# Moving the low-part split of the node features (XS) from the Vector engine to GpSimd

A Trainium2 kernel in raw Bass, reviewed for correctness before it was run.

## The reference

~~~python
import numpy as np
import jax
import jax.numpy as jnp
def _softmax(x, axis=-1):
    return jax.nn.softmax(x, axis=axis)
def _gelu(x):
    return jax.nn.gelu(x, approximate=True)
def _silu(x):
    return jax.nn.silu(x)
def _sigmoid(x):
    return jax.nn.sigmoid(x)
def _layernorm(x, axis=-1, eps=1e-05):
    m = jnp.mean(x, axis=axis, keepdims=True)
    v = jnp.var(x, axis=axis, keepdims=True)
    return (x - m) / jnp.sqrt(v + eps)
def _scatter_add(tgt, idx, src, axis=0):
    return tgt.at[idx].add(src)
def _segment_sum(src, seg, n):
    return jax.ops.segment_sum(src, seg, n)
kernel_name = 'mk_gnn_resnorm_d4_gnn_r32_a75adf'
def setup_inputs(seed: int=0):
    np.random.seed(seed)
    _w = jnp.asarray
    def _rec_inputs():
        import jax
        import jax.numpy as jnp
        _gk = jax.random.key(seed)
        x = -6.415e-05 + 1 * jax.random.normal(jax.random.fold_in(_gk, 1), (625, 512), jnp.float32)
        src = jax.random.randint(jax.random.fold_in(_gk, 2), (10000,), 0, 625, jnp.int32)
        dst = jnp.minimum((625 * jax.random.uniform(jax.random.fold_in(_gk, 3), (10000,)) ** 2.0).astype(jnp.int32), 19999)
        _o = jnp.argsort(dst, stable=True)
        src = src[_o]
        dst = dst[_o]
        edge_type_3 = jax.random.randint(jax.random.fold_in(_gk, 13), (10000,), 0, 3, jnp.int32)
        edge_weight1 = -0.00598325 + 0.997157 * jax.random.normal(jax.random.fold_in(_gk, 14), (10000, 1), jnp.float32)
        node_type_3 = jax.random.randint(jax.random.fold_in(_gk, 15), (625,), 0, 3, jnp.int32)
        return (x, src, dst, edge_type_3, edge_weight1, node_type_3)
    x, src, dst, edge_type_3, edge_weight1, node_type_3 = _rec_inputs()
    def _L0_gnn_setup():
        import jax, jax.numpy as jnp
        import numpy as np
        N_NODES = 625
        N_EDGES = 150000
        D_IN = 512
        D_OUT = 512
        N_REL = 3
        N_NT = 3
        key = jax.random.key(seed)
        ks = jax.random.split(key, 8)
        x = jax.random.normal(ks[0], (N_NODES, D_IN), dtype=jnp.float32)
        W_rel = jax.random.normal(ks[1], (N_REL, D_IN, D_OUT), dtype=jnp.float32) * 0.02
        b_rel = jnp.zeros((N_REL, D_OUT), dtype=jnp.float32)
        W_self = jax.random.normal(ks[2], (N_NT, D_IN, D_OUT), dtype=jnp.float32) * 0.02
        b_self = jnp.zeros((N_NT, D_OUT), dtype=jnp.float32)
        edge_src = jax.random.randint(ks[3], (N_EDGES,), 0, N_NODES, dtype=jnp.int32)
        edge_dst = jax.random.randint(ks[4], (N_EDGES,), 0, N_NODES, dtype=jnp.int32)
        edge_type = jax.random.randint(ks[5], (N_EDGES,), 0, N_REL, dtype=jnp.int32)
        node_type = jax.random.randint(ks[6], (N_NODES,), 0, N_NT, dtype=jnp.int32)
        return {'x': x, 'W_rel': W_rel, 'b_rel': b_rel, 'W_self': W_self, 'b_self': b_self, 'edge_src': edge_src, 'edge_dst': edge_dst, 'edge_type': edge_type, 'node_type': node_type}
    _L0_gnn_all = _L0_gnn_setup()
    _L0_gnn_in = {k: v for k, v in _L0_gnn_all.items() if k in ('W_rel', 'b_rel', 'W_self', 'b_self')}
    del _L0_gnn_all
    def _L1_gnn_setup():
        import jax, jax.numpy as jnp
        import numpy as np
        N_NODES = 3125
        N_EDGES = 25600
        D = 512
        L = 3
        LN_EPS = 1e-05
        key = jax.random.key(seed)
        ks = jax.random.split(key, 8)
        x = jax.random.normal(ks[0], (N_NODES, D), dtype=jnp.float32)
        edge_index = jax.random.randint(ks[1], (2, N_EDGES), 0, N_NODES, dtype=jnp.int32)
        scale = 1.0 / np.sqrt(D)
        W_l = jax.random.normal(ks[2], (L, D, D), dtype=jnp.float32) * scale
        W_r = jax.random.normal(ks[3], (L, D, D), dtype=jnp.float32) * scale
        b = jax.random.normal(ks[4], (L, D), dtype=jnp.float32) * 0.01
        ln_g = jnp.ones((L, D), dtype=jnp.float32)
        ln_b = jnp.zeros((L, D), dtype=jnp.float32)
        return {'x': x, 'edge_index': edge_index, 'W_l': W_l, 'W_r': W_r, 'b': b, 'ln_g': ln_g, 'ln_b': ln_b}
    _L1_gnn_all = _L1_gnn_setup()
    _L1_gnn_in = {k: v for k, v in _L1_gnn_all.items() if k in ('W_l', 'W_r', 'b', 'ln_g', 'ln_b')}
    del _L1_gnn_all
    def _L2_gnn_setup():
        import jax, jax.numpy as jnp
        import numpy as np
        N, D, E, L = (625, 512, 5000, 4)
        BN_EPS = 1e-05
        def _gine_layer(x, src, dst, edge_attr, eps, We, be, W1, b1, gamma, beta, W2, b2):
            e = edge_attr @ We + be
            m = jax.nn.relu(x[src] + e)
            agg = jax.ops.segment_sum(m, dst, num_segments=x.shape[0])
            h = ((1.0 + eps) * x + agg) @ W1 + b1
            mu = jnp.mean(h, axis=0)
            var = jnp.mean(jnp.square(h - mu), axis=0)
            h = (h - mu) * jax.lax.rsqrt(var + BN_EPS) * gamma + beta
            h = jax.nn.relu(h)
            return jax.nn.relu(h @ W2 + b2)
        key = jax.random.key(seed)
        ks = jax.random.split(key, 10)
        x = jax.random.normal(ks[0], (N, D), dtype=jnp.float32)
        edge_index = jax.random.randint(ks[1], (2, E), 0, N, dtype=jnp.int64)
        edge_attr = jax.random.normal(ks[2], (E, 1), dtype=jnp.float32)
        s1 = 1.0 / np.sqrt(D)
        params = {'eps': jnp.zeros((L,), jnp.float32), 'We': jax.random.normal(ks[3], (L, 1, D), jnp.float32) * 1.0, 'be': jnp.zeros((L, D), jnp.float32), 'W1': jax.random.normal(ks[4], (L, D, D), jnp.float32) * s1, 'b1': jnp.zeros((L, D), jnp.float32), 'gamma': jnp.ones((L, D), jnp.float32), 'beta': jnp.zeros((L, D), jnp.float32), 'W2': jax.random.normal(ks[5], (L, D, D), jnp.float32) * s1, 'b2': jnp.zeros((L, D), jnp.float32)}
        return {'x': x, 'edge_index': edge_index, 'edge_attr': edge_attr, **params}
    _L2_gnn_all = _L2_gnn_setup()
    _L2_gnn_in = {k: v for k, v in _L2_gnn_all.items() if k in ('eps', 'We', 'be', 'W1', 'b1', 'gamma', 'beta', 'W2', 'b2')}
    del _L2_gnn_all
    def _L3_gnn_setup():
        import jax, jax.numpy as jnp
        import numpy as np
        N_NODES = 10000
        N_EDGES = 5000
        D_IN = 512
        D_OUT = 512
        key = jax.random.key(seed)
        k_x, k_e, k_wl, k_wr = jax.random.split(key, 4)
        x = jax.random.normal(k_x, (N_NODES, D_IN), dtype=jnp.float32)
        edge_index = jax.random.randint(k_e, (2, N_EDGES), 0, N_NODES, dtype=jnp.int64)
        scale = 1.0 / np.sqrt(D_IN)
        W_l = jax.random.normal(k_wl, (D_IN, D_OUT), dtype=jnp.float32) * scale
        W_r = jax.random.normal(k_wr, (D_IN, D_OUT), dtype=jnp.float32) * scale
        b = jnp.zeros((D_OUT,), dtype=jnp.float32)
        return {'x': x, 'edge_index': edge_index, 'W_l': W_l, 'W_r': W_r, 'b': b}
    _L3_gnn_all = _L3_gnn_setup()
    _L3_gnn_in = {k: v for k, v in _L3_gnn_all.items() if k in ('W_l', 'W_r', 'b')}
    del _L3_gnn_all
    return {'x': x, 'src': src, 'dst': dst, 'edge_type_3': edge_type_3, 'edge_weight1': edge_weight1, 'node_type_3': node_type_3, 'L0_gnn_W_rel': _L0_gnn_in['W_rel'], 'L0_gnn_b_rel': _L0_gnn_in['b_rel'], 'L0_gnn_W_self': _L0_gnn_in['W_self'], 'L0_gnn_b_self': _L0_gnn_in['b_self'], 'L1_gnn_W_l': _L1_gnn_in['W_l'], 'L1_gnn_W_r': _L1_gnn_in['W_r'], 'L1_gnn_b': _L1_gnn_in['b'], 'L1_gnn_ln_g': _L1_gnn_in['ln_g'], 'L1_gnn_ln_b': _L1_gnn_in['ln_b'], 'L2_gnn_eps': _L2_gnn_in['eps'], 'L2_gnn_We': _L2_gnn_in['We'], 'L2_gnn_be': _L2_gnn_in['be'], 'L2_gnn_W1': _L2_gnn_in['W1'], 'L2_gnn_b1': _L2_gnn_in['b1'], 'L2_gnn_gamma': _L2_gnn_in['gamma'], 'L2_gnn_beta': _L2_gnn_in['beta'], 'L2_gnn_W2': _L2_gnn_in['W2'], 'L2_gnn_b2': _L2_gnn_in['b2'], 'L3_gnn_W_l': _L3_gnn_in['W_l'], 'L3_gnn_W_r': _L3_gnn_in['W_r'], 'L3_gnn_b': _L3_gnn_in['b']}
def reference(x, src, dst, edge_type_3, edge_weight1, node_type_3, L0_gnn_W_rel, L0_gnn_b_rel, L0_gnn_W_self, L0_gnn_b_self, L1_gnn_W_l, L1_gnn_W_r, L1_gnn_b, L1_gnn_ln_g, L1_gnn_ln_b, L2_gnn_eps, L2_gnn_We, L2_gnn_be, L2_gnn_W1, L2_gnn_b1, L2_gnn_gamma, L2_gnn_beta, L2_gnn_W2, L2_gnn_b2, L3_gnn_W_l, L3_gnn_W_r, L3_gnn_b):
    import jax
    import jax.numpy as jnp
    def _L0_gnn_ref(x, W_rel, b_rel, W_self, b_self, edge_src, edge_dst, edge_type, node_type):
        import jax, jax.numpy as jnp
        import numpy as np
        N_NODES = 625
        N_EDGES = 150000
        D_IN = 512
        D_OUT = 512
        N_REL = 3
        N_NT = 3
        xr = jnp.einsum('nd,rde->rne', x, W_rel)
        msg = xr[edge_type, edge_src] + b_rel[edge_type]
        agg = jax.ops.segment_sum(msg, edge_dst, num_segments=N_NODES)
        xs = jnp.einsum('nd,tde->tne', x, W_self)
        h_self = xs[node_type, jnp.arange(N_NODES)] + b_self[node_type]
        return jax.nn.relu(h_self + agg)
    def _L1_gnn_ref(x, edge_index, W_l, W_r, b, ln_g, ln_b):
        import jax, jax.numpy as jnp
        import numpy as np
        N_NODES = 3125
        N_EDGES = 25600
        D = 512
        L = 3
        LN_EPS = 1e-05
        src = edge_index[0]
        tgt = edge_index[1]
        n = x.shape[0]
        cnt = jax.ops.segment_sum(jnp.ones((src.shape[0],), x.dtype), tgt, num_segments=n)
        inv_cnt = (1.0 / jnp.maximum(cnt, 1.0))[:, None]
        for i in range(W_l.shape[0]):
            x_in = x
            agg = jax.ops.segment_sum(x[src], tgt, num_segments=n) * inv_cnt
            h = agg @ W_l[i].T + x @ W_r[i].T + b[i]
            mu = jnp.mean(h, axis=-1, keepdims=True)
            var = jnp.mean(jnp.square(h - mu), axis=-1, keepdims=True)
            h = (h - mu) * jax.lax.rsqrt(var + LN_EPS) * ln_g[i] + ln_b[i]
            h = jax.nn.relu(h)
            x = h + x_in
        return x
    def _L2_gnn_ref(x, edge_index, edge_attr, eps, We, be, W1, b1, gamma, beta, W2, b2):
        import jax, jax.numpy as jnp
        import numpy as np
        N, D, E, L = (625, 512, 5000, 4)
        BN_EPS = 1e-05
        def _gine_layer(x, src, dst, edge_attr, eps, We, be, W1, b1, gamma, beta, W2, b2):
            e = edge_attr @ We + be
            m = jax.nn.relu(x[src] + e)
            agg = jax.ops.segment_sum(m, dst, num_segments=x.shape[0])
            h = ((1.0 + eps) * x + agg) @ W1 + b1
            mu = jnp.mean(h, axis=0)
            var = jnp.mean(jnp.square(h - mu), axis=0)
            h = (h - mu) * jax.lax.rsqrt(var + BN_EPS) * gamma + beta
            h = jax.nn.relu(h)
            return jax.nn.relu(h @ W2 + b2)
        src, dst = (edge_index[0], edge_index[1])
        for l in range(L):
            x = _gine_layer(x, src, dst, edge_attr, eps[l], We[l], be[l], W1[l], b1[l], gamma[l], beta[l], W2[l], b2[l])
        return x
    def _L3_gnn_ref(x, edge_index, W_l, W_r, b):
        import jax, jax.numpy as jnp
        import numpy as np
        N_NODES = 10000
        N_EDGES = 5000
        D_IN = 512
        D_OUT = 512
        src = edge_index[0]
        dst = edge_index[1]
        n = x.shape[0]
        msg = x[src]
        agg = jax.ops.segment_sum(msg, dst, num_segments=n)
        deg = jax.ops.segment_sum(jnp.ones((src.shape[0],), x.dtype), dst, num_segments=n)
        mean = agg / jnp.maximum(deg, 1.0)[:, None]
        h = mean @ W_l + b + x @ W_r
        return h * jax.nn.sigmoid(h)
    edge_index = jnp.stack([src, dst])
    x = _layernorm(x + _L0_gnn_ref(x, L0_gnn_W_rel, L0_gnn_b_rel, L0_gnn_W_self, L0_gnn_b_self, src, dst, edge_type_3, node_type_3), axis=-1)
    x = _layernorm(x + _L1_gnn_ref(x, edge_index, L1_gnn_W_l, L1_gnn_W_r, L1_gnn_b, L1_gnn_ln_g, L1_gnn_ln_b), axis=-1)
    x = _layernorm(x + _L2_gnn_ref(x, edge_index, edge_weight1, L2_gnn_eps, L2_gnn_We, L2_gnn_be, L2_gnn_W1, L2_gnn_b1, L2_gnn_gamma, L2_gnn_beta, L2_gnn_W2, L2_gnn_b2), axis=-1)
    x = _layernorm(x + _L3_gnn_ref(x, edge_index, L3_gnn_W_l, L3_gnn_W_r, L3_gnn_b), axis=-1)
    return x
_drawn_inputs = setup_inputs
def setup_inputs(seed=0):
    import zlib
    import numpy as np
    out = dict(_drawn_inputs(seed))
    spreads = {'L0_gnn_b_rel': (0.0, 0.1),
     'L0_gnn_b_self': (0.0, 0.1),
     'L1_gnn_ln_g': (1.0, 0.2),
     'L1_gnn_ln_b': (0.0, 0.1),
     'L2_gnn_eps': (0.0, 2.0),
     'L2_gnn_be': (0.0, 0.1),
     'L2_gnn_b1': (0.0, 2.0),
     'L2_gnn_gamma': (1.0, 0.2),
     'L2_gnn_beta': (0.0, 0.1),
     'L2_gnn_b2': (0.0, 0.1),
     'L3_gnn_b': (0.0, 0.1)}
    factors = {'L1_gnn_b': 8.0}
    for name, (base, spread) in spreads.items():
        noise = np.random.default_rng([zlib.crc32(name.encode()), seed]).standard_normal(out[name].shape)
        drawn = base * np.exp(spread * noise) if base else spread * noise
        out[name] = jnp.asarray(drawn.astype(out[name].dtype))
    for name, factor in factors.items():
        out[name] = (out[name] * factor).astype(out[name].dtype)
    return out
~~~

## The kernel before

This version passed the check below.

Parts that the change does not touch are left out, as marked.

~~~python
from contextlib import ExitStack
import numpy as np
import concourse.bass as bass
from concourse import mybir
ALU = mybir.AluOpType
ACT = mybir.ActivationFunctionType
AX_X = mybir.AxisListType.X
F32 = mybir.dt.float32
F16 = mybir.dt.float16
BF16 = mybir.dt.bfloat16
F32R = mybir.dt.float32r
I32 = mybir.dt.int32
P = 128
N = 625
D = 512
E = 10000
NT = -(-N // P)
NP = NT * P
LAST = N - (NT - 1) * P
KT = D // P
HALF = NP // 2
EP = 125
EC = E // EP
RING = 12
GRP = 4
TE = -(-((E - NT) // P + NT) // RING) * RING
PASSES = TE // RING
PACK = 6
BITS = 3
BASE = 1 << BITS
OR = 6
ZR = 4
RECW = 5
HJOBS = ((0, 0), (1, 0), (0, 1), (1, 1), (2, 0), (2, 1), (3, 0), (3, 1))
HBANKS = (0, 1, 2, 3, 4, 7, 5, 6)
HI, LO = 0, 1
THREE = ((HI, HI), (HI, LO), (LO, HI))
LN_EPS = 1e-5
NREL = 3
TRJOBS = NT + 2
NL1 = 3
NL2 = 4
class Chain:
# ... lines 44 to 55 left out
def build(nc, x, src, dst, etype, ew, ntype, weights, b_rel, b_self, b1_l1, ln_g, ln_b,
          eps, we, be, cols, b2, b3, out):
    rec_d = nc.dram_tensor("edge_records", (P * TE, 4), I32).ap()
    xr_d = nc.dram_tensor("rel_rows", (NREL * NP, D), F32).ap()
    xg_d = nc.dram_tensor("gine_rows", (NP, D), F32).ap()
    with ExitStack() as ctx:
        def sb(name, shape, dt=F32):
            return ctx.enter_context(nc.sbuf_tensor(name, shape, dt))
        def sem(name):
            return ctx.enter_context(nc.semaphore(name))
        B = sb("block_in", [P, NT, D])
        X = sb("x_cur", [P, NT, D])
        H = sb("work", [P, NT, D])
        XT = sb("xT", [P, 2, KT, NP], F32R)
        GT = sb("gT", [P, 2, KT, NP], F32R)
        HR = H[:, :, :].rearrange("p t d -> p (t d)").rearrange("p (k n) -> p k n", k=KT)
        AT = sb("adjT", [P, 2, NT, NP], F32R)
        AN = X
        AN_tail = sb("adj_tail", [P, NT, P])
        W = [sb(f"w{i}", [P, 2, KT, D], F32R) for i in range(2)]
        ROW = [sb(f"row{i}", [P, D]) for i in range(6)]
        Z = sb("edge_rows", [P, ZR, D])
        assert ZR == KT
        WS = [sb("w_stage", [P, KT, D]), Z]
        S = [sb(f"onehot_dst{i}", [P, P]) for i in range(ZR)]
        SB = [sb(f"onehot_dst_b{i}", [P, P], BF16) for i in range(OR)]
        OS = [sb(f"onehot_src{i}", [P, NP], BF16) for i in range(OR)]
        RS = sb("records", [P, TE, 4], I32)
# ... lines 84 to 89 left out
        REC = sb("rec_sb", [EP, EC, RECW], I32)
        PAD = RS
# ... lines 92 to 121 left out
        with ExitStack() as ring:
            G = [ring.enter_context(nc.sbuf_tensor(f"gathered{i}", [P, D], F32)) for i in range(RING)]
        XS = sb("x_parts", [P, 2, NT, D], F32R)
        ps = ctx.enter_context(nc.psum_tensor("ps", [P, 8, D], F32))
# ... lines 126 to 143 left out
        w_split = sem("w_split")
        xs_hi = sem("xs_hi")
        xs_made = sem("xs_made")
        row_in = [sem(f"row{i}_in") for i in range(6)]
        dve = sem("dve_chain")
# ... lines 149 to 155 left out
        sp_step = sem("sp_step")
        pool_step = sem("pool_step")
        rec_in = sem("rec_in")
        rec_ok = sem("rec_ok")
# ... lines 160 to 208 left out
        def _(sp):
# ... lines 210 to 248 left out
            for j in (6, 7):
                sp.wait_ge(w_split, j - 1)
                w_load(j)
            with sp.Fori(0, NL1) as l:
                sp.wait_ge(x_made, l * NT + NT)
                sp.sem_inc(sp_step, 1)
                for i, r in ((0, b1_l1), (1, ln_g), (2, ln_b)):
                    sp.dma_start(ROW[i][:, :], r[bass.ds(l, 1), :].broadcast_to([P, D])).then_inc(row_in[i], 16)
                for j in (0, 1):
                    sp.wait_ge(w_split, 2 * l + 7 + j)
                    sp.sem_inc(sp_step, 1)
                    w_load_of(l, 8 + j)
            row_load(3, we[0:1, :])
            row_load(4, be[0:1, :])
            with sp.Fori(0, NL2) as l:
                for n in range(NT):
                    sp.wait_ge(xp_made, l * NT + n + 1)
# ... lines 266 to 268 left out
                sp.wait_ge(we_ok, l + 1)
                sp.sem_inc(sp_step, 1)
                sp.dma_start(ROW[3][:, :], we[bass.ds(l + 1, 1), :].broadcast_to([P, D])).then_inc(row_in[3], 16)
                sp.wait_ge(w_split, 2 * l + 13)
                sp.sem_inc(sp_step, 1)
                w_load_of(l, 14)
                sp.wait_ge(acc_done, l * NT + 2 * NT)
                sp.sem_inc(sp_step, 1)
                w_load_of(l, 15)
            row_load(0, b3)
            for n in range(NT):
                sp.wait_ge(o_made, n + 1)
                rows = P if n < NT - 1 else LAST
                sp.dma_start(out[n * P:n * P + rows, :], H[0:rows, n, :]).then_inc(o_out, 16)
            sp.wait_ge(o_out, 16 * NT)
            sp.wait_ge(row_in[3], 16 * (NL2 + 2))
            sp.wait_ge(row_in[4], 16 * (NL2 + 2))
        @block.gpsimd
        def _(gp):
            gp.memset(tri[:, :], 1.0).then_inc(tri0, 1)
            gp.memset(ident[:, :], 0.0).then_inc(tri0, 1)
            gp.memset(ones[:, :], 1.0).then_inc(consts, 1)
            gp.wait_ge(tri0, 2)
            gp.affine_select(out=tri[:, :], in_=tri[:, :], compare_op=ALU.is_gt, fill=0.0, base=0,
                             pattern=[[1, P]], channel_multiplier=-1).then_inc(consts, 1)
            gp.affine_select(out=ident[:, :], in_=ident[:, :], compare_op=ALU.not_equal, fill=1.0, base=0,
                             pattern=[[-1, P]], channel_multiplier=1).then_inc(consts, 1)
            gp.iota(iota_f[:, :], [[1, P]], base=0, channel_multiplier=0,
                    allow_small_or_imprecise_dtypes=True).then_inc(consts, 1)
            gp.iota(iota_h[:, :], [[1, NP]], base=0, channel_multiplier=0,
                    allow_small_or_imprecise_dtypes=True).then_inc(consts, 1)
            gp.iota(iota_t[:, :], [[1, TE]], base=0, channel_multiplier=0,
                    allow_small_or_imprecise_dtypes=True).then_inc(consts, 1)
            gp.wait_ge(pad_out, 16)
            gp.wait_ge(rec_made, 1)
            for c in range(EC):
                gp.indirect_dma_start(rec_d, bass.IndirectOffsetOnAxis(ap=REC[:, c, 4:5], axis=0),
                                      REC[:, c, 0:4], None).then_inc(scat, 16)
            def gather(table, column, used):
                for t in range(TE):
                    if t % GRP == 0:
                        gp.wait_ge(ring_free, used + t + GRP)
                        gp.sem_inc(pool_step, 1)
                    gp.indirect_dma_start(G[t % RING][:, :], None, table,
                                          bass.IndirectOffsetOnAxis(ap=RS[:, t, column:column + 1], axis=0))\
                        .then_inc(gath[t % RING], 16)
            gp.sem_inc(ring_free, RING)
            gp.wait_ge(rec_in, 16)
            gp.wait_ge(xr_out, 16 * NREL * NT)
            gather(xr_d, 1, 0)
            with gp.Fori(0, NL2) as l:
                gp.wait_ge(xg_out, (l + 1) * (16 * NT))
                gp.sem_inc(pool_step, 1)
                gather(xg_d, 0, l * TE + TE)
        @block.tensor
        def _(pe):
            def transposes(bank, rows, n=None):
                for k in range(KT):
                    mm = pe.transpose(ps[:, bank, k * P:(k + 1) * P], rows[:, k * P:(k + 1) * P], ident[:, :])
                mm.then_inc(tr_done, 1)
            def natural(bank, lt, w, n, first=True, last=True):
                for k in range(KT):
                    for a, b in THREE:
                        mm = pe.matmul(ps[:, bank, :], lt[:, a, k, n * P:(n + 1) * P], w[:, b, k, :],
                                       start=first and k == 0 and (a, b) == THREE[0],
                                       stop=last and k == KT - 1 and (a, b) == THREE[-1])
                return mm
            def zeros(bank, open_):
                return pe.matmul(ps[:, bank, :], zero[:, 0:P], zero[:, :], start=open_, stop=not open_)
            def buckets(i, k):
                word = pe.value_load(packed[0:1, bass.ds(i * (RING // PACK) + k // PACK, 1)],
                                     min_val=0, max_val=BASE ** PACK - 1)
                return [pe.snap((word >> (BITS * m)) & (BASE - 1), min_val=0, max_val=NT - 1) for m in range(PACK)]
            pe.wait_ge(consts, 6)
            pe.wait_ge(tot_made, 1)
            tot = run[:, :, EC - 1]
            pe.matmul(ps[:, 7, 0:NT], tri[:, :], tot, start=True, stop=True)
            pe.matmul(ps[:, 7, NT:2 * NT], ones[:, :], tot, start=True, stop=True).then_inc(pre_made, 1)
            pe.wait_ge(x_in, 16 * NT)
            for n in range(NT):
                transposes(n, B[:, n, :])
            pe.wait_ge(tr_out, NT)
            for q in range(2 * NREL * NT):
                j, n = divmod(q, NT)
                if n == 0:
                    pe.wait_ge(w_split, j + 1)
                if q == 2:
                    pe.wait_ge(pre_read, 1)
                if q >= 8:
                    pe.wait_ge(prod_out, q - 7)
                natural((5 + q) % 8, XT, W[j % 2], n).then_inc(prod_done, 1)
            pe.wait_ge(prod_out, 2 * NREL * NT)
            pe.wait_ge(bucket_made, 1)
            for b in range(7):
                zeros(b, True)
            with pe.Fori(0, PASSES) as i:
                for k in range(RING):
                    if k % PACK == 0:
# ... lines 367 to 377 left out
            for b in range(NT):
                pe.wait_ge(cnt_out, b + 1)
                zeros(b, True)
            with pe.Fori(0, PASSES) as i:
                for k in range(RING):
                    if k % PACK == 0:
# ... lines 384 to 405 left out
            def mean_layer(l, last_x, wcount):
# ... lines 407 to 409 left out
                for a in range(2 * KT):
# ... lines 411 to 415 left out
                    for n in range(NT):
                        if a == 0:
                            pe.wait_ge(xs_made, wcount["xs"] + n + 1)
                        for p, q in THREE:
                            mm = pe.matmul(ps[:, (5, 6, 7, 2, 3, 4, 0, 1)[a], 0:HALF],
                                           XS[:, p, n, f * P:(f + 1) * P],
                                           AT[:, q, n, hf * HALF:(hf + 1) * HALF],
                                           start=n == 0 and (p, q) == THREE[0],
# ... lines 424 to 426 left out
                for n in range(NT):
# ... lines 428 to 436 left out
                    natural((5, 6, 7, 0, 1)[n], GT, W[1], n, first=False).then_inc(prod_done, 1)
            with pe.Fori(0, NL1) as l:
                mean_layer(l, l * NT, {"tr": l * NT + NT, "agg": l * (2 * KT), "w": l * 2 + 6, "xs": l * NT})
            T2 = NT + NL1 * NT
            X2 = NT + NL1 * NT + NT
            with pe.Fori(0, NL2) as l:
                pe.wait_ge(x_made, l * NT + X2)
                for b in range(NT):
                    zeros(b, True)
                with pe.Fori(0, PASSES) as i:
                    for k in range(RING):
                        if k % PACK == 0:
# ... lines 449 to 478 left out
                for k in range(KT):
                    pe.wait_ge(ht_out, l * KT + k + 1)
                    for n in range(NT):
# ... lines 482 to 485 left out
                        if k == KT - 1:
                            mm.then_inc(prod_done, 1)
            mean_layer(NL1, X2 + NL2 * NT,
                       {"tr": T2 + NL2 * NT, "agg": NL1 * 2 * KT, "w": 20, "xs": NT + NL1 * NT})
        @block.scalar
        def _(act):
            def tr_evac(bank, to, n, count):
                act.wait_ge(tr_done, count)
                nc.scalar.copy(to[:, HI, :, n * P:(n + 1) * P],
                               ps[:, bank, :].rearrange("p (k m) -> p k m", k=KT)).then_inc(tr_hi, 1)
            def w_high(j, landed, done):
# ... lines 497 to 499 left out
                for k in range(KT):
                    ins = nc.scalar.copy(W[j % 2][:, HI, k, :], WS[j % 2][:, k, :])
                ins.then_inc(w_hi, 1)
            def x_high(n, count):
                act.wait_ge(x_made, count)
                nc.scalar.copy(XS[:, HI, n, :], X[:, n, :]).then_inc(xs_hi, 1)
            def root(count, n):
                act.wait_ge(ln_var, count)
                nc.scalar.activation(sd[:, n:n + 1], mv[:, n, 1:2], ACT.Sqrt, bias=epst[:, 0:1])\
                    .then_inc(ln_sd, 1)
# ... lines 510 to 525 left out
            def block_end(ln_before, x_before, parts, adj=False):
                for n in range(NT if not adj else TRJOBS):
                    if adj:
                        act.wait_ge(adj_tr, n + 1)
                        to, of = adj_part(HI, n)
                        nc.scalar.copy(to, of).then_inc(adj_hi, 1)
                    if n < NT:
# ... lines 533 to 539 left out
            def mean_layer(tr, agg, landed, done):
# ... lines 541 to 544 left out
                for a in range(2 * KT):
                    f, hf = divmod(a, 2)
                    act.wait_ge(agg_done, agg + a + 1)
                    nc.scalar.copy(GT[:, HI, f, hf * HALF:(hf + 1) * HALF],
                                   ps[:, (5, 6, 7, 2, 3, 4, 0, 1)[a], 0:HALF]).then_inc(agg_hi, 1)
            with act.Fori(0, NL1) as l:
                mean_layer(l * NT + NT, l * (2 * KT), l * 16 + 64, l * NT + 2 * NREL * NT)
                for n in range(NT):
                    root(l * NT + NT + n + 1, n)
                    x_high(n, l * NT + NT + n + 1)
            block_end(NT + NL1 * NT, NT + NL1 * NT, False)
            X2 = NT + NL1 * NT + NT
            T2 = NT + NL1 * NT
            with act.Fori(0, NL2) as l:
                act.wait_ge(row_in[3], l * 16 + 32)
                act.wait_ge(x_made, l * NT + X2)
                nc.scalar.copy(we_psum, ROW[3][:, :]).then_inc(we_ok, 1)
                w_high(0, l * 16 + 112, l * NT + (2 * NREL + NL1) * NT)
                w_high(1, l * 16 + 112, None)
                with act.Fori(0, PASSES) as i:
                    for k in range(RING):
                        act.wait_ge(ring_free, (l * PASSES + i + PASSES + 1) * RING + k + 1)
# ... lines 567 to 573 left out
                def h_high(o):
                    act.wait_ge(ht_norm, l * KT + o + 1)
                    nc.scalar.activation(XT[:, HI, o, :], HR[:, o, :], ACT.Relu).then_inc(ht_hi, 1)
                act.wait_ge(lcol_made, l + 1)
                for a, (o, hf) in enumerate(HJOBS):
# ... lines 579 to 585 left out
                for n in range(NT):
                    act.wait_ge(xp_made, l * NT + NT + n + 1)
                    nc.scalar.activation(X[:, n, :], X[:, n, :], ACT.Relu).then_inc(x_made, 1)
            block_end(NT + NL1 * NT + NT, X2 + NL2 * NT, True)
            mean_layer(T2 + NL2 * NT, NL1 * 2 * KT, 16 * 11, (2 * NREL + NL1 + NL2) * NT)
            for n in range(NT):
                act.wait_ge(sg_in, n + 1)
                nc.scalar.activation(X[:, n, :], H[:, n, :], ACT.Sigmoid).then_inc(sg_out, 1)
            for n in range(NT):
                root(NT + NL1 * NT + NT + NT + n + 1, n)
        @block.vector
        def _(v):
# ... lines 598 to 610 left out
            v.tensor_copy(REC[:, :, 0], e_src[:, :])
            link(v.tensor_copy(REC[:, :, 3].bitcast(F32), e_w[:, :]))
            v.scalar_tensor_tensor(out=REC[:, :, 1], in0=e_typ[:, :], scalar=float(NP), in1=e_src[:, :],
                                   op0=ALU.mult, op1=ALU.add)
            for b in range(NT):
                ins = v.tensor_scalar(oh[:, b, :], bk[:, :], float(b), None, ALU.is_equal)
            link(ins)
            for b in range(NT):
                ins = v.tensor_tensor_scan(run[:, b, :], oh[:, b, :], one80[:, :], 0.0, ALU.add, ALU.add)
            ins.then_inc(tot_made, 1)
            v.wait_ge(pre_made, 1)
            link(v.tensor_scalar(basei[:, :], ps[:, 7, NT:2 * NT], float(P - 1), None, ALU.add))
            link(v.tensor_scalar(basei[:, :], basei[:, :], 7, None, ALU.arith_shift_right))
            link(v.tensor_copy(base[:, 0, :], basei[:, :]))
            link(v.memset(base[:, 3, :], 0.0))
            link(v.tensor_tensor_scan(base[:, 1, :], base[:, 0, :], base[:, 3, :], 0.0, ALU.add, ALU.add))
            link(v.tensor_tensor(base[:, 2, :], base[:, 1, :], base[:, 0, :], ALU.subtract))
            link(v.tensor_scalar(base[:, 2, :], base[:, 2, :], float(P), -1.0, ALU.mult, ALU.add))
            ins = v.tensor_tensor(base[:, 3, :], base[:, 2, :], ps[:, 7, 0:NT], ALU.add)
            link(ins)
            v.sem_inc(pre_read, 1)
            for b in range(NT):
                ins = v.scalar_tensor_tensor(out=run[:, b, :], in0=run[:, b, :], scalar=base[0:EP, 3, b:b + 1],
                                             in1=oh[:, b, :], op0=ALU.add, op1=ALU.mult)
            link(ins)
            link(v.tensor_reduce(slot[:, :], run[:, :, :].rearrange("p b c -> p c b"), AX_X, ALU.add))
            link(v.tensor_copy(ti[:, :], slot[:, :]))
            v.tensor_scalar(ti2[:, :], ti[:, :], P - 1, None, ALU.bitwise_and)
            link(v.tensor_scalar(ti[:, :], ti[:, :], 7, None, ALU.arith_shift_right))
            v.scalar_tensor_tensor(out=REC[:, :, 4], in0=ti2[:, :], scalar=float(TE), in1=ti[:, :],
                                   op0=ALU.mult, op1=ALU.add).then_inc(rec_made, 1)
            def tr_low(bank, to, n, count):
                v.wait_ge(tr_hi, count)
                v.tensor_tensor(to[:, LO, :, n * P:(n + 1) * P], ps[:, bank, :].rearrange("p (k m) -> p k m", k=KT),
                                to[:, HI, :, n * P:(n + 1) * P].bitcast(F32), ALU.subtract).then_inc(tr_out, 1)
            def w_low(j, count):
                v.wait_ge(w_hi, count)
                v.tensor_tensor(W[j % 2][:, LO, :, :], WS[j % 2][:, :, :], W[j % 2][:, HI, :, :].bitcast(F32),
                                ALU.subtract).then_inc(w_split, 1)
            def x_low(n, count):
                v.wait_ge(xs_hi, count)
                v.tensor_tensor(XS[:, LO, n, :], X[:, n, :], XS[:, HI, n, :].bitcast(F32),
                                ALU.subtract).then_inc(xs_made, 1)
            for n in range(NT):
                tr_low(n, XT, n, n + 1)
            w_low(0, 1)
            v.wait_ge(consts, 6)
            link(v.tensor_scalar(tf[:, 0, :], iota_t[:, :], base[0:1, 1, 0:1], None, ALU.is_ge))
            for b in range(1, NT - 1):
                link(v.scalar_tensor_tensor(out=tf[:, b % 2, :], in0=iota_t[:, :], scalar=base[0:1, 1, b:b + 1],
                                            in1=tf[:, 1 - b % 2, :], op0=ALU.is_ge, op1=ALU.add))
            of_tile = tf[:, (NT - 2) % 2, :].rearrange("o (g m) -> o g m", m=PACK)
            word = tf[:, 1 - (NT - 2) % 2, 0:TE // PACK]
            link(v.tensor_copy(word, of_tile[:, :, 0]))
            for m in range(1, PACK):
                link(v.scalar_tensor_tensor(out=word, in0=of_tile[:, :, m], scalar=float(BASE ** m), in1=word,
                                            op0=ALU.mult, op1=ALU.add))
            v.tensor_copy(packed[:, :], word).then_inc(bucket_made, 1)
            v.wait_ge(small_in, 48)
            for t in range(NREL):
                ins = v.tensor_scalar(mask[:, t, :], nti[:, :], float(t), None, ALU.is_equal)
            link(v.tensor_scalar(eps1[:, :], eps1[:, :], 1.0, None, ALU.add))
            for t in range(NREL):
                v.wait_ge(row_in[3 + t], 16)
            for q in range(NREL * NT):
                r, n = divmod(q, NT)
                if n == 0:
                    w_low(r + 1, r + 2)
                v.wait_ge(prod_done, q + 1)
                v.wait_ge(row_in[r], 16)
                to = G[q][:, :] if q < RING else X[:, q - RING, :]
                v.tensor_tensor(to, ps[:, (5 + q) % 8, :], ROW[r][:, :], ALU.add).then_inc(prod_out, 1)
                if r == 0:
                    link(v.tensor_scalar(H[:, n, :], ROW[3][:, :], mask[:, 0, n:n + 1], None, ALU.mult))
                else:
                    link(v.scalar_tensor_tensor(out=H[:, n, :], in0=ROW[3 + r][:, :], scalar=mask[:, r, n:n + 1],
                                                in1=H[:, n, :], op0=ALU.mult, op1=ALU.add))
            for q in range(NREL * NT, 2 * NREL * NT):
                t, n = divmod(q - NREL * NT, NT)
                if n == 0 and t < NREL - 1:
                    w_low(NREL + t + 1, NREL + t + 2)
                v.wait_ge(prod_done, q + 1)
# ... lines 693 to 699 left out
            wt = RS[:, :, 3].bitcast(F32)
            v.sem_inc(oh_used, OR)
            with v.Fori(0, PASSES) as i:
                for k in range(RING):
                    v.wait_ge(oh_used, i * RING + k + 1)
                    v.tensor_scalar(SB[k % OR][:, :], iota_h[:, 0:P], dl[:, bass.ds(i * RING + k, 1)], None,
                                    ALU.is_equal)
                    v.tensor_scalar(OS[k % OR][:, :], iota_h[:, :], srcf[:, bass.ds(i * RING + k, 1)], None,
                                    ALU.is_equal).then_inc(oh_made, 1)
            v.wait_ge(cnt_out, 2 * NT)
            link(v.tensor_tensor(rstd[:, :], deg[:, 0, :], deg[:, 1, :], ALU.add))
            link(v.tensor_scalar(rstd[:, :], rstd[:, :], 1.0, None, ALU.max))
            v.reciprocal(rstd[:, :], rstd[:, :]).then_inc(deg_made, 1)
            def adj_low(a):
                v.wait_ge(adj_hi, a + 1)
                to, of = adj_part(LO, a)
                v.tensor_tensor(to, of, adj_part(HI, a)[0].bitcast(F32), ALU.subtract).then_inc(adj_out, 1)
            v.sem_inc(z_free, ZR)
            with v.Fori(0, PASSES) as i:
                for k in range(RING):
                    v.wait_ge(ring_free, i * RING + k + 1 + RING - ZR)
                    v.tensor_scalar(S[k % ZR][:, :], iota_f[:, :], dl[:, bass.ds(i * RING + k, 1)], None,
                                    ALU.is_equal).then_inc(s_made, 1)
            def stats(rows, n):
                link(v.bn_stats(st[:, n, 0, :], rows))
                v.sem_inc(dve_step, 1)
                v.bn_aggr(mv[:, n, :], st[:, n, 0, :]).then_inc(ln_var, 1)
            def normed(to, rows, n, ln_count):
                v.wait_ge(ln_sd, ln_count)
                link(v.reciprocal(rstd[:, n:n + 1], sd[:, n:n + 1]))
                return v.tensor_scalar(to, rows, mv[:, n, 0:1], rstd[:, n:n + 1], ALU.subtract, ALU.mult)
            for n in range(NT):
                v.wait_ge(acc_done, n + 1)
                link(v.tensor_tensor(H[:, n, :], ps[:, n, :], H[:, n, :], ALU.add))
                link(v.scalar_tensor_tensor(out=H[:, n, :], in0=H[:, n, :], scalar=0.0, in1=B[:, n, :],
                                            op0=ALU.max, op1=ALU.add))
                stats(H[:, n, :], n)
                adj_low(n)
            for n in range(NT):
                v.wait_ge(adj_tr, n + 1)
                normed(X[:, n, :], H[:, n, :], n, n + 1).then_inc(x_made, 1)
                if n < TRJOBS - NT:
                    adj_low(NT + n)
                if n:
                    x_low(n - 1, n)
            x_low(NT - 1, NT)
            def mean_parts(tr, agg, w):
                for n in range(NT):
                    tr_low((2 + n) % 5, XT, n, tr + n + 1)
                w_low(0, w + 1)
                w_low(1, w + 2)
                for a in range(2 * KT):
                    f, hf = divmod(a, 2)
                    v.wait_ge(agg_hi, agg + a + 1)
                    v.tensor_tensor(GT[:, LO, f, hf * HALF:(hf + 1) * HALF],
                                    ps[:, (5, 6, 7, 2, 3, 4, 0, 1)[a], 0:HALF],
                                    GT[:, HI, f, hf * HALF:(hf + 1) * HALF].bitcast(F32),
                                    ALU.subtract).then_inc(agg_out, 1)
            def block_end(ln_before):
                for n in range(NT):
                    link(v.tensor_tensor(H[:, n, :], X[:, n, :], B[:, n, :], ALU.add))
                    stats(H[:, n, :], n)
                for n in range(NT):
                    normed(X[:, n, :], H[:, n, :], n, ln_before + n + 1).then_inc(x_made, 1)
            v.wait_ge(b_made, NT)
            PER1 = 6 * NT
            with v.Fori(0, NL1) as l:
                chain.enter(l * PER1)
                mean_parts(l * NT + NT, l * (2 * KT), l * 2 + 6)
                for n in range(NT):
                    v.wait_ge(prod_done, l * NT + 2 * NREL * NT + n + 1)
                    if n == 0:
                        for i in range(3):
                            v.wait_ge(row_in[i], l * 16 + 32)
                    link(v.tensor_tensor(H[:, n, :], ps[:, (5, 6, 7, 0, 1)[n], :], ROW[0][:, :], ALU.add))
                    stats(H[:, n, :], n)
                    link(normed(H[:, n, :], H[:, n, :], n, l * NT + NT + n + 1))
                    link(v.tensor_tensor(H[:, n, :], H[:, n, :], ROW[1][:, :], ALU.mult))
                    link(v.tensor_tensor(H[:, n, :], H[:, n, :], ROW[2][:, :], ALU.add))
                    ins = v.scalar_tensor_tensor(out=X[:, n, :], in0=H[:, n, :], scalar=0.0, in1=X[:, n, :],
                                                 op0=ALU.max, op1=ALU.add)
                    ins.then_inc(x_made, 1)
                    if n:
                        x_low(n - 1, l * NT + NT + n)
                x_low(NT - 1, l * NT + NT + NT)
                chain.leave(PER1, NL1)
            block_end(NT + NL1 * NT)
            v.wait_ge(row_in[4], 32)
            X2 = NT + NL1 * NT + NT
            T2 = NT + NL1 * NT
            for n in range(NT):
                v.wait_ge(x_made, X2 - NT + n + 1)
                v.tensor_tensor(H[:, n, :], X[:, n, :], ROW[4][:, :], ALU.add).then_inc(xp_made, 1)
            v.wait_ge(b_made, 2 * NT)
            PER2 = 6 * KT + NT
            with v.Fori(0, NL2) as l:
                chain.enter(l * PER2)
                v.tensor_copy(lcol[:, :, :], colt[:, :, bass.ds(l, 1), :].rearrange("p a o k -> p a (o k)"))\
                    .then_inc(lcol_made, 1)
                v.wait_ge(we_ok, l + 1)
                v.sem_inc(dve_step, 1)
                w_low(0, l * 2 + 13)
                w_low(1, l * 2 + 14)
                v.wait_ge(w_split, l * 2 + 14)
                v.sem_inc(dve_step, 1)
                with v.Fori(0, PASSES) as i:
                    for k in range(RING):
                        v.wait_ge(z_free, (l * PASSES + i) * RING + k + 1)
                        v.tensor_scalar(S[k % ZR][:, :], iota_f[:, :], dl[:, bass.ds(i * RING + k, 1)], None,
                                        ALU.is_equal).then_inc(s_made, 1)
                        v.wait_ge(gath[k], (l * PASSES + i + PASSES) * 16 + 16)
                        v.scalar_tensor_tensor(out=Z[:, k % ZR, :], in0=we_psum,
                                               scalar=wt[:, bass.ds(i * RING + k, 1)], in1=G[k][:, :],
                                               op0=ALU.mult, op1=ALU.add).then_inc(ring_free, 1)
                v.wait_ge(x_made, l * NT + X2)
                def g(n):
                    v.wait_ge(acc_done, l * NT + NT + n + 1)
                    v.scalar_tensor_tensor(out=H[:, n, :], in0=X[:, n, :], scalar=eps1[:, bass.ds(l, 1)],
                                           in1=ps[:, n, :], op0=ALU.mult, op1=ALU.add).then_inc(g_made, 1)
                for n in range(NT + 2):
                    if n < NT:
                        g(n)
                    if n >= 2:
                        tr_low(5 + (n - 2) % 3, GT, n - 2, l * NT + T2 + n - 1)
                def h_stats(o, hf):
                    v.wait_ge(ht_raw, l * (2 * KT) + HJOBS.index((o, hf)) + 1)
                    link(v.bn_stats(st[:, o, hf, :], HR[:, o, 0:HALF] if hf == 0 else HR[:, o, HALF:N]))
                def h_norm(o):
                    v.wait_ge(bn_sd, l * KT + o + 1)
                    link(v.reciprocal(rstd[:, o:o + 1], sd[:, o:o + 1]))
                    link(v.tensor_tensor(sc[:, 0, o:o + 1], rstd[:, o:o + 1], lcol[:, 1, o:o + 1], ALU.mult))
                    link(v.tensor_tensor(msc[:, o:o + 1], mv[:, o, 0:1], sc[:, 0, o:o + 1], ALU.mult))
                    link(v.tensor_tensor(sc[:, 1, o:o + 1], lcol[:, 2, o:o + 1], msc[:, o:o + 1], ALU.subtract))
                    v.tensor_scalar(HR[:, o, :], HR[:, o, :], sc[:, 0, o:o + 1], sc[:, 1, o:o + 1], ALU.mult,
                                    ALU.add).then_inc(ht_norm, 1)
                def h_low(o):
                    v.wait_ge(ht_hi, l * KT + o + 1)
                    v.scalar_tensor_tensor(out=XT[:, LO, o, :], in0=HR[:, o, :], scalar=0.0,
                                           in1=XT[:, HI, o, :].bitcast(F32), op0=ALU.max,
                                           op1=ALU.subtract).then_inc(ht_out, 1)
                for o in range(KT):
                    h_stats(o, 0)
                    if o:
                        h_norm(o - 1)
                    h_stats(o, 1)
                    v.sem_inc(dve_step, 1)
                    v.bn_aggr(mv[:, o, :], st[:, o, :, :].rearrange("p a s -> p (a s)")).then_inc(bn_var, 1)
                    if o:
                        h_low(o - 1)
                h_norm(KT - 1)
                h_low(KT - 1)
                v.wait_ge(row_in[5], l * 16 + 32)
                v.wait_ge(row_in[4], l * 16 + 48)
                for n in range(NT):
                    v.wait_ge(prod_done, l * NT + (2 * NREL + NL1) * NT + n + 1)
                    link(v.tensor_tensor(X[:, n, :], ps[:, n, :], ROW[5][:, :], ALU.add))
                    v.scalar_tensor_tensor(out=H[:, n, :], in0=X[:, n, :], scalar=0.0, in1=ROW[4][:, :],
                                           op0=ALU.max, op1=ALU.add).then_inc(xp_made, 1)
                chain.leave(PER2, NL2)
            v.wait_ge(x_made, X2 + NL2 * NT)
            block_end(NT + NL1 * NT + NT)
            for n in range(NT):
                x_low(n, NT + NL1 * NT + n + 1)
            mean_parts(T2 + NL2 * NT, NL1 * 2 * KT, 20)
            v.wait_ge(row_in[0], 16 * (NL1 + 2))
            v.wait_ge(b_made, 3 * NT)
            PR3 = (2 * NREL + NL1 + NL2) * NT
            for n in range(NT):
                v.wait_ge(prod_done, PR3 + n + 1)
                v.tensor_tensor(H[:, n, :], ps[:, (5, 6, 7, 0, 1)[n], :], ROW[0][:, :], ALU.add).then_inc(sg_in, 1)
                v.wait_ge(sg_out, n + 1)
                link(v.tensor_tensor(X[:, n, :], X[:, n, :], H[:, n, :], ALU.mult))
                link(v.tensor_tensor(X[:, n, :], X[:, n, :], B[:, n, :], ALU.add))
                stats(X[:, n, :], n)
            for n in range(NT):
                normed(H[:, n, :], X[:, n, :], n, NT + NL1 * NT + NT + NT + n + 1).then_inc(o_made, 1)
def kernel(**inputs):
    import concourse.bacc as _bacc
    from concourse.bass_utils import run_bass_kernel_spmd as _run
    a = {k: np.asarray(v) for k, v in inputs.items()}
    nodes = np.pad(a["node_type_3"], (0, NP - N)).reshape(NT, P).T
    cols = np.stack([a["L2_gnn_" + c].reshape(NL2, KT, P).transpose(2, 0, 1) for c in ("b1", "gamma", "beta")],
                    axis=1)
    again = lambda r: np.concatenate([r, r[:1]])
    pairs = [(a["L1_gnn_W_r"][i].T, a["L1_gnn_W_l"][i].T) for i in range(NL1)]
    pairs += [(a["L2_gnn_W1"][i], a["L2_gnn_W2"][i]) for i in range(NL2)]
    pairs += [(a["L3_gnn_W_r"], a["L3_gnn_W_l"])]
    weights = np.stack([*a["L0_gnn_W_rel"], *a["L0_gnn_W_self"], *(w for p in pairs for w in p)])
    given = {
        "x": a["x"], "src": a["src"].reshape(EP, EC), "dst": a["dst"].reshape(EP, EC),
        "etype": a["edge_type_3"].reshape(EP, EC), "ew": a["edge_weight1"].reshape(EP, EC), "ntype": nodes,
        "weights": weights, "b_rel": a["L0_gnn_b_rel"], "b_self": a["L0_gnn_b_self"],
        "b1_l1": a["L1_gnn_b"], "ln_g": a["L1_gnn_ln_g"], "ln_b": a["L1_gnn_ln_b"],
        "eps": a["L2_gnn_eps"].reshape(1, NL2), "we": again(a["L2_gnn_We"].reshape(NL2, D)),
        "be": again(a["L2_gnn_be"]), "cols": cols,
        "b2": a["L2_gnn_b2"], "b3": a["L3_gnn_b"].reshape(1, D),
    }
    nc = _bacc.Bacc("TRN2", target_bir_lowering=False, num_devices=1)
    arrays, args = {}, []
    for name, v in given.items():
        arrays[f"in_{name}"] = np.ascontiguousarray(v)
        args.append(nc.dram_tensor(f"in_{name}", v.shape, mybir.dt.from_np(v.dtype), kind="ExternalInput").ap())
    args.append(nc.dram_tensor("out_0", (N, D), F32, kind="ExternalOutput").ap())
# ... lines 903 to 905 left out
~~~

## The change

The aggregation matmuls use a two-part split of X, with a rounded high part made by the Scalar engine and a remainder made by a subtraction. The change moves that subtraction from the Vector engine, which is the busy one, to GpSimd, which is idle between the first edge gather and the gathers of the third block. GpSimd waits on `xs_hi` for each tile, writes `XS[:, LO, n, :]` and raises `xs_made`, which the Tensor engine already waits on. Since XS shares space with the gather ring, GpSimd also waits for its own last subtraction before it starts the next gathers.

~~~diff
--- before.py
+++ after.py
@@ -315,12 +315,23 @@
             gp.sem_inc(ring_free, RING)
             gp.wait_ge(rec_in, 16)
             gp.wait_ge(xr_out, 16 * NREL * NT)
             gather(xr_d, 1, 0)
+            def x_lows(count):
+                for n in range(NT):
+                    gp.wait_ge(xs_hi, count + n + 1)
+                    gp.sem_inc(pool_step, 1)
+                    gp.tensor_tensor(XS[:, LO, n, :], X[:, n, :], XS[:, HI, n, :].bitcast(F32),
+                                     ALU.subtract).then_inc(xs_made, 1)
+            x_lows(0)
+            with gp.Fori(0, NL1) as l:
+                x_lows(l * NT + NT)
+            gp.wait_ge(xs_made, NT + NL1 * NT)
             with gp.Fori(0, NL2) as l:
                 gp.wait_ge(xg_out, (l + 1) * (16 * NT))
                 gp.sem_inc(pool_step, 1)
                 gather(xg_d, 0, l * TE + TE)
+            x_lows(NT + NL1 * NT)
         @block.tensor
         def _(pe):
             def transposes(bank, rows, n=None):
                 for k in range(KT):
@@ -646,12 +657,8 @@
             def w_low(j, count):
                 v.wait_ge(w_hi, count)
                 v.tensor_tensor(W[j % 2][:, LO, :, :], WS[j % 2][:, :, :], W[j % 2][:, HI, :, :].bitcast(F32),
                                 ALU.subtract).then_inc(w_split, 1)
-            def x_low(n, count):
-                v.wait_ge(xs_hi, count)
-                v.tensor_tensor(XS[:, LO, n, :], X[:, n, :], XS[:, HI, n, :].bitcast(F32),
-                                ALU.subtract).then_inc(xs_made, 1)
             for n in range(NT):
                 tr_low(n, XT, n, n + 1)
             w_low(0, 1)
             v.wait_ge(consts, 6)
@@ -739,11 +746,8 @@
                 v.wait_ge(adj_tr, n + 1)
                 normed(X[:, n, :], H[:, n, :], n, n + 1).then_inc(x_made, 1)
                 if n < TRJOBS - NT:
                     adj_low(NT + n)
-                if n:
-                    x_low(n - 1, n)
-            x_low(NT - 1, NT)
             def mean_parts(tr, agg, w):
                 for n in range(NT):
                     tr_low((2 + n) % 5, XT, n, tr + n + 1)
                 w_low(0, w + 1)
@@ -778,11 +782,8 @@
                     link(v.tensor_tensor(H[:, n, :], H[:, n, :], ROW[2][:, :], ALU.add))
                     ins = v.scalar_tensor_tensor(out=X[:, n, :], in0=H[:, n, :], scalar=0.0, in1=X[:, n, :],
                                                  op0=ALU.max, op1=ALU.add)
                     ins.then_inc(x_made, 1)
-                    if n:
-                        x_low(n - 1, l * NT + NT + n)
-                x_low(NT - 1, l * NT + NT + NT)
                 chain.leave(PER1, NL1)
             block_end(NT + NL1 * NT)
             v.wait_ge(row_in[4], 32)
             X2 = NT + NL1 * NT + NT
@@ -857,10 +858,8 @@
                                            op0=ALU.max, op1=ALU.add).then_inc(xp_made, 1)
                 chain.leave(PER2, NL2)
             v.wait_ge(x_made, X2 + NL2 * NT)
             block_end(NT + NL1 * NT + NT)
-            for n in range(NT):
-                x_low(n, NT + NL1 * NT + n + 1)
             mean_parts(T2 + NL2 * NT, NL1 * 2 * KT, 20)
             v.wait_ge(row_in[0], 16 * (NL1 + 2))
             v.wait_ge(b_made, 3 * NT)
             PR3 = (2 * NREL + NL1 + NL2) * NT
~~~

## The check

The check is the build for the chip, then a run in the instruction-level simulator with its race detector on. The run must end, and the outputs must be finite and agree with the reference within bounds. The ways it can end:

A. it passes
B. a data race: two accesses to the same memory (SBUF, PSUM or DRAM) that nothing orders, a PSUM bank conflict among them
C. a semaphore race: a wait that different increments can meet, or an increment or clear that is not ordered with a wait and can change what the wait sees
D. deadlock or hang: instructions wait on each other for ever, whether the build finds the cycle, the simulator stops, or the run times out
E. NaN or inf turns up in an output or on the way
F. wrong values: finite, but they differ from the reference by more than the check allows
G. a read of memory that was never written or still holds another tile's data, or an access out of bounds
H. the build refuses the kernel: no space, an operand or instruction that the hardware rules do not allow, or a check of the builder such as low-precision accumulation
I. the chip stops the program with an error

## The review, before the run

**Counts on `xs_hi` and `xs_made`.** `x_lows(0)` covers 1..5. The loop `x_lows(l * NT + NT)` covers 6..10, 11..15 and 16..20. The last call covers 21..25. The Tensor engine waits for `wcount["xs"] + n + 1`: 1..5, 6..10 and 11..15 in the three L1 trips, then 21..25 in the final layer. No increment is missing. GpSimd is now the only incrementer of `xs_made`, in order, so no semaphore race is visible.

**Deadlock.** The GpSimd order is first gather, 20 subtractions, four gathers, five subtractions. That matches the order in which ACT raises `xs_hi`. None of the early subtractions needs a later gather. Safe.

**XS against the gather ring.** XS is allocated after the `ring` stack closes, so it lies over G. It takes 2·5·2 KiB = 20 KiB of 24 KiB, which puts the low parts over G[5..9].
- First writes: `xs_hi` follows `x_made`, which follows every `acc_done`, so the Tensor engine has finished reading G.
- Next gathers: `gp.wait_ge(xs_made, NT + NL1 * NT)` orders GpSimd's own writes. `xg_out` follows the end of L1, so the Tensor engine's reads of XS are over.
- Final XS writes come after all four gathers are consumed. Safe.

**XS low rewritten while the Tensor engine reads it.** `xs_hi` of a trip follows `x_made`, then `prod_done`, then the aggregation matmuls. Safe.

**Dtype and build.** GpSimd reads and writes only SBUF here. Shapes are [128, 512], with an F32R output as before. There is no PSUM operand. The arithmetic is unchanged.

**X against the new reader.** The old `x_low` ran on the Vector engine, the same engine that rewrites X in the L1 trips and in `block_end`, and the waits of that engine's own `link` chain kept the read before the rewrite. Its wait on `xs_hi` also covered ACT's read. GpSimd is a separate engine, and the Trainium skill ("Trainium Architecture — The Big Picture") says engines order themselves only through semaphores. Each generation of X therefore needs a path from `xs_made` to the next write of X:
- Generation 1..5: rewritten in L1 trip 0 after `prod_done`. The Tensor engine raises that after waiting on all five `xs_made`. Ordered.
- Generations 6..10 and 11..15: the same path through trips 1 and 2. Ordered.
- Generation 21..25: ACT's Sigmoid overwrites X after `sg_in`, which follows `prod_done` of the final layer, which waited on `xs_made` 21..25. Ordered.
- Generation 16..20: made at the end of L1 trip 2, and no matmul consumes it. The first wait that covers it is GpSimd's own `gp.wait_ge(xs_made, NT + NL1 * NT)`, and that guards the ring, not the next write of X.

After trip 2 the Vector engine runs `block_end(NT + NL1 * NT)`. There `normed(X[:, n, :], H[:, n, :], n, ...)` overwrites each tile of X. Its only cross-engine wait is `v.wait_ge(ln_sd, ln_count)`, raised by ACT's `root`.

ACT's `x_high` precedes that root in ACT's own order, so ACT's read of X is covered. ACT's visible code ahead of that root has no wait that covers GpSimd's reads for counts 16..20. Nothing orders GpSimd's read of `X[:, n, :]` for counts 16..20 before the Vector write of the same bytes.

By time the read probably wins. The Vector engine first does five additions and five sets of statistics, while one GpSimd subtraction of 512 elements takes about a microsecond. The values would then likely be right, and the low part is discarded anyway. A detector that asks for an ordering will still report the pair. A Vector wait on `xs_made` for 20 before `block_end`, or skipping the unused last split, would close it.

**Least trust:** the Vector engine's `block_end` after the L1 loop, against `x_lows` of trip `l = 2`. Only ACT lines left out of the listing could hide a wait, and the old code gave no reason for one.

Chances: A 10%, B 82%, C 2%, D 2%, E 0.5%, F 1%, G 0.5%, H 1.5%, I 0.5%.
Forecast: B

## The result

The version failed with a data race.

~~~text
RaceCondition: Single-core race (core 0)
WRITE(x_cur) without proper synchronization with prior op READ(x_cur) which is Pool instruction #193, but this WRITE is only synchronized with Pool instructions through #192.
Prior Instruction I-823 :  PL TensorTensor out=[dt.float32r@x_parts_set+2560:[[5120, 128], [1, 512]]] in=[dt.float32@x_cur_set:[[2560, 128], [1, 512]], dt.float32@x_parts_set:[[5120, 128], [1, 512]]] op=AluOpType.subtract  update:S[xs_made]++1
Current Instruction I-4720 : DVE TensorScalarPtr wait:S[dve_chain]>=167 out=[dt.float32@x_cur_set:[[2560, 128], [1, 512]]] in=[dt.float32@work_set:[[2560, 128], [1, 512]], dt.float32@mv_set:[[10, 128], [1, 1]], dt.float32@rstd_set:[[5, 128], [1, 1]]] op0=AluOpType.subtract reverse0=False op1=AluOpType.mult reverse1=False apply_transpose=False is_tensor_scalar_addr=False is_scalar_tensor_tensor=False is_tensor_tensor_scan=False negate_second_output=False  update:S[x_made]++1
~~~

## The repair

A later version passed the same check. Against the failing version:

~~~diff
--- before.py
+++ after.py
@@ -778,18 +778,19 @@
                     link(v.tensor_tensor(H[:, n, :], ps[:, (5, 6, 7, 0, 1)[n], :], ROW[0][:, :], ALU.add))
                     stats(H[:, n, :], n)
                     link(normed(H[:, n, :], H[:, n, :], n, l * NT + NT + n + 1))
                     link(v.tensor_tensor(H[:, n, :], H[:, n, :], ROW[1][:, :], ALU.mult))
                     link(v.tensor_tensor(H[:, n, :], H[:, n, :], ROW[2][:, :], ALU.add))
                     ins = v.scalar_tensor_tensor(out=X[:, n, :], in0=H[:, n, :], scalar=0.0, in1=X[:, n, :],
                                                  op0=ALU.max, op1=ALU.add)
                     ins.then_inc(x_made, 1)
                 chain.leave(PER1, NL1)
+            v.wait_ge(xs_made, NT + NL1 * NT)
             block_end(NT + NL1 * NT)
             v.wait_ge(row_in[4], 32)
             X2 = NT + NL1 * NT + NT
             T2 = NT + NL1 * NT
             for n in range(NT):
                 v.wait_ge(x_made, X2 - NT + n + 1)
                 v.tensor_tensor(H[:, n, :], X[:, n, :], ROW[4][:, :], ALU.add).then_inc(xp_made, 1)
             v.wait_ge(b_made, 2 * NT)
             PER2 = 6 * KT + NT
~~~

## Why

**The fault.** The change moves a read of X from the Vector engine to GpSimd: `gp.tensor_tensor(XS[:, LO, n, :], X[:, n, :], ...)`. When the Vector engine made that read, its later writes of X came behind it in its own stream, with waits of its own `link` chain between them. Now every later write of X needs a chain of semaphores that starts at `xs_made`.

**Which write.** The tool names a Vector write of `x_cur` with inputs `work`, `mv` and `rstd`. That is a `normed(X[:, n, :], H[:, n, :], ...)`, and its output carries no offset, so n is 0. Three places make this call.

- The first, after the first gather, has no earlier GpSimd read, because `x_lows(0)` waits for `xs_hi`, which follows that write's `x_made`.
- The last, in `block_end` after the L2 loop, is covered. GpSimd passes `gp.wait_ge(xs_made, NT + NL1 * NT)` before the L2 gathers, and the Vector engine waits on `gath` for those gathers.
- The one left is `block_end(NT + NL1 * NT)` after the L1 loop.

**Which read.** The prior instruction writes `x_parts_set+2560`. XS has 2·5·512 = 5120 elements per partition, so 2560 is LO at n = 0. Before this `block_end`, GpSimd reads tile 0 for `xs_made` counts 1, 6, 11 and 16. The Tensor engine waits for 1..5, 6..10 and 11..15 in the three L1 trips, and the Vector engine waits on `prod_done` behind it. So counts 1, 6 and 11 are ordered.

Count 16, made in the last trip (l = 2), has no matmul behind it. The Vector engine is therefore ordered only up to count 15, the GpSimd subtraction just before. This fits "only synchronized with Pool instructions through #192" against "#193".

In `block_end`, the only cross-engine wait before the write is `v.wait_ge(ln_sd, ln_count)`. ACT raises it in `root`. ACT's own `x_high` read comes before that root in ACT's stream, but no ACT line shown ahead of that root waits for GpSimd's reads of the last trip.

**The repair.** The single added line is `v.wait_ge(xs_made, NT + NL1 * NT)` before `block_end(NT + NL1 * NT)`. The value is 20. GpSimd alone raises `xs_made`, in order, so 20 means all five reads of the last trip are finished. The tool stopped at tile 0. Tiles 1 to 4 have the same gap, and the one wait closes all five.

The line cannot hang. Counts 16..20 need `xs_hi` 16..20, which need `x_made` from the last L1 trip, and all of that precedes the wait in the Vector engine's order. It is a real ordering, so it cures the race and does not merely silence the check. The diff holds no other line.

**Not settled.** The evidence does not show whether the read and the write ever overlapped in time, nor what the wait costs in time. The rule by which the tool numbers GpSimd instructions is not shown either. The trip above rests on elimination in the code and does not depend on that number.

## On a chip

The missing order is real on a chip too, since engines run unsynchronised except through semaphores (the Trainium skill, "Trainium Architecture — The Big Picture"). By the code the output should still be right: a late read would spoil only the low parts counted 16..20, which no matmul shown reads before counts 21..25 replace them. No chip run is shown.

## The review in hindsight

The review forecast B and named the racing pair. The step that decided it was the list of X generations, each followed from `xs_made` to the next write of X. That list showed "Generation 16..20: made at the end of L1 trip 2, and no matmul consumes it", and then that `block_end` waits only on `ln_sd`. Its first suggested cure is the line the repair added.

The other suggestion, "skipping the unused last split", is incomplete as it stands. `gp.wait_ge(xs_made, NT + NL1 * NT)` needs 20 increments and the final layer waits for 21..25. With five increments removed and those numbers left alone, GpSimd would wait for ever (not run). The review did not say that the counts must move too.

## What to carry to other kernels

When an operation moves to another engine, list its reads as well as its output, and for each buffer it reads find the next write and the semaphore path to it. Waits within the old engine's own stream may have been the only thing that ordered the two. Check the last trip of a loop separately: a consumer that orders every other trip may not exist there. Where the new engine's result is unused, no consumer waits for it, yet its read of the source still has to finish before the source is overwritten.
